# A change to a kernel

A Trainium2 kernel in raw Bass. Each change is traced through the code before it is run; then its result is given, and at the end why.

## The inputs

The reference program's inputs, by name, type and shape:

~~~text
x: float32 [8, 256, 512]
ctx_2048: float32 [8, 256, 512]
L0_attn_Wq: float32 [512, 512]
L0_attn_Wk: float32 [512, 128]
L0_attn_Wv: float32 [512, 128]
L0_attn_Wo: float32 [512, 512]
L0_xattn_Wq: float32 [512, 512]
L0_xattn_bq: float32 [512]
L0_xattn_Wk: float32 [512, 512]
L0_xattn_bk: float32 [512]
L0_xattn_Wv: float32 [512, 512]
L0_xattn_bv: float32 [512]
L0_xattn_Wo: float32 [512, 512]
L0_xattn_bo: float32 [512]
L0_ffn_gate_weight: float32 [64, 512]
L0_ffn_inv_mapping: int32 [8, 8]
L0_ffn_mask_up_W: float32 [8, 512, 8]
L0_ffn_gate_W: float32 [8, 352, 512]
L0_ffn_gate_qa: float32 [8, 8, 8, 512]
L0_ffn_gate_qb: float32 [8, 8, 352, 8]
L0_ffn_gate_scale: float32 [8, 352]
L0_ffn_up_W: float32 [8, 352, 512]
L0_ffn_up_qa: float32 [8, 8, 8, 512]
L0_ffn_up_qb: float32 [8, 8, 352, 8]
L0_ffn_up_scale: float32 [8, 352]
L0_ffn_down_W: float32 [8, 512, 352]
L0_ffn_down_qa: float32 [8, 8, 8, 352]
L0_ffn_down_qb: float32 [8, 8, 512, 8]
L0_ffn_down_scale: float32 [8, 512]
L0_ffn_sh_gate_W: float32 [704, 512]
L0_ffn_sh_up_W: float32 [704, 512]
L0_ffn_sh_down_W: float32 [512, 704]
~~~

## The kernel

This version passes the check below. Parts that the changes do not touch are left out, as marked.

~~~python
from contextlib import ExitStack
import concourse.bass as bass
from concourse import mybir
ALU = mybir.AluOpType
ACT = mybir.ActivationFunctionType
F32, F32R = mybir.dt.float32, mybir.dt.float32r
AX_X = mybir.AxisListType.X
P = 128
B, S, D = 8, 256, 512
T = B * S
NT = T // P
KC = D // P
TB = 512
NB = T // TB
F, K8, R8, I = 8, 8, 8, 352
# ... lines 16 to 24 left out
KV, G, HD = 4, 4, 32
NEG = -1e30
NH = KV * G
# ... lines 28 to 36 left out
        body(b, False, False)
    body(B - 1, False, True)
class Steps:
    def __init__(self, eng, sem, per, turn):
        self.eng, self.sem, self.per, self.turn, self.n = eng, sem, per, turn, 0
    def did(self, instruction):
        instruction.then_inc(self.sem, 1)
        self.n += 1
    def settle(self):
        self.eng.wait_ge(self.sem, self.turn * self.per + self.n)
    def close(self):
        assert self.n == self.per, self.n
def alone(eng, past):
    eng.sem_inc(past, 1)
class Splitter:
    def __init__(self, nc, ctx):
        self.nc = nc
        self.landed = [ctx.enter_context(nc.semaphore(f"weights_landed{n}")) for n in range(4)]
        self.loads = [0] * 4
        self.high, self.low = ctx.enter_context(nc.semaphore("split_high")), ctx.enter_context(nc.semaphore("split_low"))
        self.done = 0
    def split(self, loads, sync=None, gpsimd=None):
        nc, before = self.nc, self.done
        with ExitStack() as ctx:
            raws = [ctx.enter_context(nc.sbuf_tensor(f"land_{hi.tensor.name}", list(hi.shape), F32)) for _, hi, _ in loads]
            block = ctx.enter_context(nc.Block())
            for n in range(len(loads)):
                self.loads[n] += 1
            @block.sync
            def _(sp):
                for n, (src, _, _) in enumerate(loads):
                    sp.dma_start(raws[n][:], src).then_inc(self.landed[n], 16)
                if sync:
                    sync(sp)
            if gpsimd:
                block.gpsimd(gpsimd)
            @block.scalar
            def _(act):
                for n, (_, hi, _) in enumerate(loads):
                    act.wait_ge(self.landed[n], 16 * self.loads[n])
                    nc.scalar.activation(hi, raws[n][:], ACT.Copy).then_inc(self.high, 1)
            @block.vector
            def _(dve):
                for n, (_, hi, lo) in enumerate(loads):
                    dve.wait_ge(self.high, before + n + 1)
                    nc.vector.tensor_tensor(lo, raws[n][:], hi.bitcast(F32), ALU.subtract).then_inc(self.low, 1)
                dve.wait_ge(self.low, before + len(loads))
            self.done += len(loads)
def attention(nc, splitter, A, ident, bo, x2T, xtok):
    with ExitStack() as ctx:
        def sb(name, shape, dt=F32):
            return ctx.enter_context(nc.sbuf_tensor(name, shape, dt))
        def sem(name):
            return ctx.enter_context(nc.semaphore(name))
        WQH, WQL = sb("WQH", [P, KC, D], F32R), sb("WQL", [P, KC, D], F32R)
        WKH, WKL = sb("WKH", [P, KC, P], F32R), sb("WKL", [P, KC, P], F32R)
        WOH, WOL = sb("WOH", [P, G, D], F32R), sb("WOL", [P, G, D], F32R)
        wv = sb("wv_sb", [P, KC, P])
        identR = sb("identR", [P, P], F32R)
        mask_f = sb("mask_f", [P, KV, P + S])
        mask0, mask1 = sb("mask0", [P, KV, P], F32R), sb("mask1", [P, 2, S], F32R)
        xT, x_in = sb("xT_raw", [P, KC, S]), sb("x_raw", [P, 2, D])
        XH, XL = sb("aXH", [P, KC, S], F32R), sb("aXL", [P, KC, S], F32R)
        QH, QL = sb("QH", [P, G, S], F32R), sb("QL", [P, G, S], F32R)
        KH, KL = sb("KH", [P, KV, S], F32R), sb("KL", [P, KV, S], F32R)
        V = sb("V", [P, 2, P])
        p0, p1 = sb("p0", [P, 2, KV, P]), sb("p1", [P, 2, KV, S])
        PT = sb("PT", [P, 2, KV, 3 * P])
        OH, OL = sb("OH", [P, G, S], F32R), sb("OL", [P, G, S], F32R)
        nm, sums, rinv = (sb(n, [P, 2, 8]) for n in ("nm", "sums", "rinv"))
        xs = sb("xs", [P, 2, D])
        st, mv, ve, rstd, half = sb("st", [P, 2, 6]), sb("mv", [P, 2, 2]), sb("ve", [P, 2]), sb("rstd", [P, 2]), sb("half", [P, 2])
        s_ps = [ctx.enter_context(nc.psum_tensor(f"s_ps{i}", [P, 512], F32)) for i in range(3)]
        t_ps = [ctx.enter_context(nc.psum_tensor(f"t_ps{i}", [P, 4, P], F32)) for i in range(3)]
        j_ps = [ctx.enter_context(nc.psum_tensor(f"j_ps{i}", [P, 512], F32)) for i in range(2)]
        l_w, l_x, l_xt = sem("l_w"), sem("l_x"), sem("l_xt")
        consts, const_r, past = sem("consts"), sem("const_r"), sem("past")
        xh_rdy, xl_rdy = sem("a_xh"), sem("a_xl")
        proj_done, hi_rdy, lo_rdy, v_rdy = sem("proj_done"), sem("hi_rdy"), sem("lo_rdy"), sem("v_rdy")
        s_done, max_rdy, exp_done, rinv_rdy, norm_rdy = (sem(n) for n in ("s_done", "max_rdy", "exp_done", "rinv_rdy", "norm_rdy"))
        t_done, pt_act, pt_dve, o_done, oh_rdy, ol_rdy = (sem(n) for n in ("t_done", "pt_act", "pt_dve", "o_done", "oh_rdy", "ol_rdy"))
        wo_done, r_rdy, ve_rdy, rstd_rdy, xs_rdy, xt_done, xt_act, xt_dve, xtok_rdy = (
            sem(n) for n in ("wo_done", "r_rdy", "ve_rdy", "rstd_rdy", "xs_rdy", "xt_done", "xt_act", "xt_dve", "xtok_rdy"))
        dve_steps = sem("dve_steps")
        NPJ = G + 2
        U = 3
        SCALE = HD ** -0.5
        def first_loads(sp):
            sp.dma_start(xT[:], A["xT"][:, :, 0:S]).then_inc(l_xt, 16)
            sp.dma_start(x_in[:], A["x"][0:S, :].rearrange("(i p) n -> p i n", p=P)).then_inc(l_x, 16)
            sp.dma_start(wv[:], A["wv"]).then_inc(l_w, 16)
            sp.dma_start(bo[:], A["xbo"].partition_broadcast(P)).then_inc(l_w, 16)
        def constants(pool):
            nc.gpsimd.memset(mask_f[:], 0.0).then_inc(consts, 1)
            nc.gpsimd.memset(half[:], -0.5).then_inc(consts, 1)
            nc.gpsimd.memset(KH[:].bitcast(F32), 0.0).then_inc(consts, 1)
            nc.gpsimd.memset(KL[:].bitcast(F32), 0.0).then_inc(consts, 1)
            pool.wait_ge(consts, 1)
            nc.gpsimd.affine_select(out=mask_f[:, :, 0:P], in_=mask_f[:, :, 0:P], compare_op=ALU.is_ge, fill=NEG,
                                    base=0, pattern=[[0, KV], [-1, P]], channel_multiplier=1).then_inc(consts, 1)
            nc.gpsimd.affine_select(out=mask_f[:, 0:2, P:P + S], in_=mask_f[:, 0:2, P:P + S], compare_op=ALU.is_ge, fill=NEG,
                                    base=P, pattern=[[0, 2], [-1, S]], channel_multiplier=1).then_inc(consts, 1)
        splitter.split([(A["wk"], WKH[:], WKL[:]), (A["wq"], WQH[:], WQL[:]), (A["wo"], WOH[:], WOL[:])], first_loads, constants)
        block = ctx.enter_context(nc.Block())
        @block.sync
        def _(sp):
            def batch(b, first, last):
                if not last:
                    sp.wait_ge(proj_done, NPJ * (b + 1))
                    alone(sp, past)
                    sp.dma_start(xT[:], A["xT"][:, :, bass.ds((b + 1) * S, S)]).then_inc(l_xt, 16)
                    sp.wait_ge(r_rdy, 2 * (b + 1))
                    alone(sp, past)
                    sp.dma_start(x_in[:], A["x"][bass.ds((b + 1) * S, S), :].rearrange("(i p) n -> p i n", p=P)).then_inc(l_x, 16)
            over_batches(sp, batch)
        @block.gpsimd
        def _(pool):
            pool.wait_ge(l_w, 32)
            def rows_out(b):
                for i in range(2):
                    pool.wait_ge(xs_rdy, 2 * b + i + 1)
                    alone(pool, past)
                    nc.gpsimd.tensor_tensor(xtok[:, bass.ds(2 * b + i, 1), :], xs[:, i:i + 1, :], bo[:].unsqueeze(1),
                                            ALU.add).then_inc(xtok_rdy, 1)
            def batch(b, first, last):
                for g in range(G):
                    u = g % 2
                    pool.wait_ge(rinv_rdy, G * b + g + 1)
                    nc.gpsimd.tensor_tensor(p0[:, u], p0[:, u], rinv[:, u, 0:4].unsqueeze(2).to_broadcast([P, KV, P]), ALU.mult)
                    nc.gpsimd.tensor_tensor(p1[:, u], p1[:, u], rinv[:, u, 4:8].unsqueeze(2).to_broadcast([P, KV, S]),
                                            ALU.mult).then_inc(norm_rdy, 1)
                    if g == 1 and not first:
                        rows_out(b - 1)
                for i in range(2):
                    pool.wait_ge(ve_rdy, 2 * b + i + 1)
                    nc.gpsimd.tensor_tensor(rstd[:, i:i + 1], ve[:, i:i + 1], half[:, i:i + 1], ALU.pow).then_inc(rstd_rdy, 1)
                if last:
                    rows_out(b)
            over_batches(pool, batch)
        @block.scalar
        def _(act):
            copy = lambda out, src: nc.scalar.activation(out, src, ACT.Copy)
            def split_x(b):
                act.wait_ge(l_xt, 16 * (b + 1))
                after(act, proj_done, NPJ * b)
                copy(XH[:], xT[:]).then_inc(xh_rdy, 1)
            def k_high(b):
                act.wait_ge(proj_done, NPJ * b + 1)
                after(act, s_done, U * G * b)
                for kv in range(KV):
                    rows = slice(HD * kv, HD * kv + HD)
                    done = copy(KH[rows, kv, :], s_ps[0][rows, 0:S])
                done.then_inc(hi_rdy, 1)
            def q_high(b, g):
                act.wait_ge(proj_done, NPJ * b + g + 2)
                nc.scalar.activation(QH[:, g, :], s_ps[(g + 1) % 3][:, 0:S], ACT.Copy, scale=SCALE).then_inc(hi_rdy, 1)
            def v_copy(b):
                act.wait_ge(proj_done, NPJ * b + NPJ)
                copy(V[:].rearrange("p i v -> p (i v)"), j_ps[0][:, 0:S]).then_inc(v_rdy, 1)
            def exps(b, g):
                u = g % 2
                for unit, kvs in enumerate(((0, 1, 2, 3), (0, 1), (2, 3))):
                    act.wait_ge(max_rdy, U * (G * b + g) + unit + 1)
                    for kv in kvs:
                        n = kv if unit == 0 else 4 + kv
                        probs, keys = (p0, P) if unit == 0 else (p1, S)
                        at = (kv - kvs[0]) * keys
                        done = nc.scalar.activation(probs[:, u, kv, :], s_ps[unit][:, at:at + keys], ACT.Exp,
                                                    bias=nm[:, u, n:n + 1], accum_out=sums[:, u, n:n + 1])
                    done.then_inc(exp_done, 1)
            def pt_copy(b, g):
                act.wait_ge(t_done, G * b + g + 1)
                copy(PT[:, g % 2, :, 0:P], t_ps[0][:])
                copy(PT[:, g % 2, :, 2 * P:3 * P], t_ps[2][:]).then_inc(pt_act, 1)
            def o_copy(b, g):
                act.wait_ge(o_done, G * b + g + 1)
                copy(OH[:, g, :], j_ps[g % 2][:, 0:S]).then_inc(oh_rdy, 1)
            def features_out(b):
                for i in range(2):
                    act.wait_ge(xt_done, 2 * b + i + 1)
                    alone(act, past)
                    copy(x2T[:, 0:2, bass.ds(b * S + i * P, P)], t_ps[i][:, 0:2, :]).then_inc(xt_act, 1)
            act.wait_ge(consts, 6)
            copy(mask0[:], mask_f[:, :, 0:P]).then_inc(const_r, 1)
            copy(mask1[:], mask_f[:, 0:2, P:P + S]).then_inc(const_r, 1)
            copy(identR[:], ident[:]).then_inc(const_r, 1)
            split_x(0)
            k_high(0)
            for g in range(G):
# ... lines 226 to 257 left out
        def _(dve):
# ... lines 259 to 262 left out
            def k_low(b):
                dve.wait_ge(hi_rdy, (G + 1) * b + 1)
                for kv in range(KV):
                    rows = slice(HD * kv, HD * kv + HD)
                    done = sub(KL[rows, kv, :], s_ps[0][rows, 0:S], KH[rows, kv, :].bitcast(F32))
                done.then_inc(lo_rdy, 1)
            def q_low(b, g):
                dve.wait_ge(hi_rdy, (G + 1) * b + g + 2)
                nc.vector.scalar_tensor_tensor(QL[:, g, :], s_ps[(g + 1) % 3][:, 0:S], SCALE, QH[:, g, :].bitcast(F32),
                                               ALU.mult, ALU.subtract).then_inc(lo_rdy, 1)
            def maximum(b, g, unit):
                u = g % 2
                at, heads = ((0, 4), (4, 2), (6, 2))[unit]
                dve.wait_ge(s_done, U * (G * b + g) + unit + 1)
                nc.vector.tensor_reduce(nm[:, u, at:at + heads], s_ps[unit][:].rearrange("p (v s) -> p v s", v=heads), AX_X,
                                        ALU.max, negate=True).then_inc(max_rdy, 1)
            def reciprocals(b, g):
                u = g % 2
                dve.wait_ge(exp_done, U * (G * b + g + 1))
                nc.vector.reciprocal(rinv[:, u, :], sums[:, u, :]).then_inc(rinv_rdy, 1)
            def pt_copy(b, g):
                dve.wait_ge(t_done, G * b + g + 1)
                nc.vector.tensor_copy(PT[:, g % 2, :, P:2 * P], t_ps[1][:]).then_inc(pt_dve, 1)
            def o_low(b, g):
                dve.wait_ge(oh_rdy, G * b + g + 1)
# ... lines 288 to 293 left out
            def features_out(b):
                for i in range(2):
                    dve.wait_ge(xt_act, 2 * b + i + 1)
                    alone(dve, past)
# ... lines 298 to 300 left out
            for g in range(G):
                q_low(0, g)
            def batch(b, first, last):
                own = Steps(dve, dve_steps, 2 * 2, b)
                def maxima(g):
                    for unit in range(U):
                        maximum(b, g, unit)
                maximum(b, 0, 0)
                if not first:
                    norm_out(b - 1)
                maximum(b, 0, 1)
                maximum(b, 0, 2)
                if not first:
                    features_out(b - 1)
                reciprocals(b, 0)
                maxima(1)
                reciprocals(b, 1)
                pt_copy(b, 0)
                maxima(2)
                if not last:
                    split_x(b + 1)
                reciprocals(b, 2)
                o_low(b, 0)
                pt_copy(b, 1)
                maxima(3)
                reciprocals(b, 3)
                o_low(b, 1)
                pt_copy(b, 2)
                if not last:
                    k_low(b + 1)
                o_low(b, 2)
                if not last:
                    q_low(b + 1, 0)
                    q_low(b + 1, 1)
                pt_copy(b, 3)
                if not last:
                    q_low(b + 1, 2)
                    q_low(b + 1, 3)
                o_low(b, 3)
                dve.wait_ge(l_x, 16 * (b + 1))
                after(dve, xtok_rdy, 2 * b)
                for i in range(2):
                    dve.wait_ge(wo_done, 2 * b + i + 1)
                    nc.vector.tensor_tensor(xs[:, i, :], j_ps[i][:], x_in[:, i, :], ALU.add).then_inc(r_rdy, 1)
                    dve.wait_ge(r_rdy, 2 * b + i + 1)
                    own.did(nc.vector.bn_stats(st[:, i, :], xs[:, i, :]))
                    own.settle()
                    alone(dve, past)
                    own.did(nc.vector.bn_aggr(mv[:, i, :], st[:, i, :]))
                    own.settle()
                    nc.vector.tensor_scalar(ve[:, i:i + 1], mv[:, i, 1:2], EPS, None, ALU.add).then_inc(ve_rdy, 1)
                own.close()
                if last:
                    norm_out(b)
                    features_out(b)
            over_batches(dve, batch)
        @block.tensor
        def _(pe):
            mm = nc.tensor.matmul
            def three(out, wh, wl, xh, xl, first, last):
                mm(out, wh, xh, start=first, stop=False)
                mm(out, wh, xl, start=False, stop=False)
                return mm(out, wl, xh, start=False, stop=last)
            def keys(b):
                pe.wait_ge(xl_rdy, b + 1)
                after(pe, exp_done, U * (G * b - 1) + 1 if not isinstance(b, int) or b else 0)
                for k in range(KC):
                    done = three(s_ps[0][:, 0:S], WKH[:, k, :], WKL[:, k, :], XH[:, k, :], XL[:, k, :], k == 0, k == KC - 1)
                done.then_inc(proj_done, 1)
            def queries(b, g):
                if g < 2:
                    after(pe, exp_done, U * (G * b - 1) + g + 2 if not isinstance(b, int) or b else 0)
                else:
                    pe.wait_ge(lo_rdy, (G + 1) * b + g - 1)
                for k in range(KC):
                    c = slice(g * P, (g + 1) * P)
                    done = three(s_ps[(g + 1) % 3][:, 0:S], WQH[:, k, c], WQL[:, k, c], XH[:, k, :], XL[:, k, :], k == 0, k == KC - 1)
                done.then_inc(proj_done, 1)
            def vals(b):
                after(pe, r_rdy, 2 * b - 1)
                for i in range(2):
                    for k in range(KC):
                        done = mm(j_ps[0][:, i * P:(i + 1) * P], xT[:, k, i * P:(i + 1) * P], wv[:, k, :],
# ... lines 384 to 399 stand in the diff
                after(pe, pt_act, G * b + g)
                after(pe, pt_dve, G * b + g)
                if g == 0:
                    after(pe, xt_dve, 2 * b)
                for kv in range(KV):
                    nc.tensor.transpose(t_ps[0][:, kv, :], p0[:, u, kv, :], ident[:])
                    nc.tensor.transpose(t_ps[1][:, kv, :], p1[:, u, kv, 0:P], ident[:])
                    done = nc.tensor.transpose(t_ps[2][:, kv, :], p1[:, u, kv, P:S], ident[:])
                done.then_inc(t_done, 1)
            def values(b, g):
                u = g % 2
                pe.wait_ge(pt_act, G * b + g + 1)
                pe.wait_ge(pt_dve, G * b + g + 1)
                if g == 0:
                    pe.wait_ge(v_rdy, b + 1)
                if g < 2:
                    after(pe, r_rdy, 2 * b)
                else:
                    pe.wait_ge(ol_rdy, G * b + g - 1)
                for kv in range(KV):
                    mm(j_ps[g % 2][HD * kv:HD * kv + HD, 0:S], V[:, 0, HD * kv:HD * kv + HD], PT[:, u, kv, 0:S],
                       start=True, stop=False)
                for kv in range(KV):
                    done = mm(j_ps[g % 2][HD * kv:HD * kv + HD, P:S], V[:, 1, HD * kv:HD * kv + HD], PT[:, u, kv, S:S + P],
                              start=False, stop=True)
                done.then_inc(o_done, 1)
            def outputs(b):
                for i in range(2):
                    for g in range(G):
                        t = slice(i * P, (i + 1) * P)
                        if i == 0:
                            pe.wait_ge(ol_rdy, G * b + g + 1)
                        done = three(j_ps[i][:], OH[:, g, t], OL[:, g, t], WOH[:, g, :], WOL[:, g, :], g == 0, g == G - 1)
                    done.then_inc(wo_done, 1)
            def turn_rows(b):
                pe.wait_ge(pt_act, G * (b + 1))
                pe.wait_ge(pt_dve, G * (b + 1))
                for i in range(2):
                    pe.wait_ge(xs_rdy, 2 * b + i + 1)
                    for c in range(KC):
                        done = nc.tensor.transpose(t_ps[i][:, c, :], xs[:, i, c * P:(c + 1) * P], ident[:])
                    done.then_inc(xt_done, 1)
            pe.wait_ge(l_w, 32)
            pe.wait_ge(const_r, 3)
            keys(0)
            for g in range(G):
                queries(0, g)
            def batch(b, first, last):
                scores(b, 0)
                if not first:
                    turn_rows(b - 1)
                scores(b, 1)
                vals(b)
                turn(b, 0)
                scores(b, 2)
                values(b, 0)
                turn(b, 1)
                scores(b, 3)
                values(b, 1)
                turn(b, 2)
                if last:
                    values(b, 2)
                    turn(b, 3)
                    values(b, 3)
                else:
                    keys(b + 1)
                    values(b, 2)
                    queries(b + 1, 0)
                    queries(b + 1, 1)
                    turn(b, 3)
                    queries(b + 1, 2)
                    queries(b + 1, 3)
                    values(b, 3)
                outputs(b)
                if last:
                    turn_rows(b)
            over_batches(pe, batch)
def cross(nc, splitter, A, ident, x2T, xtok):
    with ExitStack() as ctx:
        def sb(name, shape, dt=F32):
            return ctx.enter_context(nc.sbuf_tensor(name, shape, dt))
        def sem(name):
            return ctx.enter_context(nc.semaphore(name))
# ... lines 483 to 487 left out
        apart_f, apart, identR = sb("apart_f", [P, 8, 2, NH]), sb("apart", [P, 8, 2, NH], F32R), sb("xidentR", [P, P], F32R)
        PB = sb("pb", [P, 32, 4, 2 * NH])
        l_c, l_b, consts, const_r = sem("l_c"), sem("l_b"), sem("x_consts"), sem("x_const_r")
# ... lines 491 to 511 left out
        VR, VT = sb("vr", [P, 2, NH, HD]), sb("xVT", [P, 32, HD])
        pr = sb("pr", [P, 4, 8, 32])
        top, sums, rinv = (sb("x" + n, [P, 4, 8]) for n in ("top", "sums", "rinv"))
# ... lines 515 to 520 left out
        past = sem("x_past")
        ch_rdy, cl_rdy, xh_rdy, xl_rdy = sem("x_ch"), sem("x_cl"), sem("x_xh"), sem("x_xl")
        proj_done, kt_rdy, vr_rdy, qt_rdy = sem("x_proj"), sem("x_kt"), sem("x_vr"), sem("x_qt")
        kb_rdy, vb_rdy, qb_rdy = sem("x_kb"), sem("x_vb"), sem("x_qb")
        s_done, max_rdy, sub_rdy, exp_done, sum_rdy, rinv_rdy, norm_rdy = (
            sem("x_" + n) for n in ("s_done", "max_rdy", "sub_rdy", "exp_done", "sum_rdy", "rinv_rdy", "norm_rdy"))
        vt_rdy, pb_rdy, o_done, oh_rdy, ol_rdy = (sem("x_" + n) for n in ("vt_rdy", "pb_rdy", "o_done", "oh_rdy", "ol_rdy"))
        wo_done, r_rdy, ve_rdy, rstd_rdy, xs_rdy, xt_done, xt_rdy, xtok_rdy = (
            sem("x_" + n) for n in ("wo_done", "r_rdy", "ve_rdy", "rstd_rdy", "xs_rdy", "xt_done", "xt_rdy", "xtok_rdy"))
        dve_steps = sem("x_dve_steps")
# ... lines 531 to 541 left out
        def _(sp):
            def context(b):
                sp.wait_ge(cl_rdy, b)
                alone(sp, past)
# ... lines 546 to 551 left out
        def _(pool):
# ... lines 553 to 562 left out
            def divide(b, w):
                pool.wait_ge(rinv_rdy, 2 * b + w + 1)
                part = slice(2 * w, 2 * w + 2)
# ... lines 566 to 570 left out
            def rows_out(b, i):
                pool.wait_ge(xs_rdy, 2 * b + i + 1)
                alone(pool, past)
# ... lines 574 to 605 left out
        def _(act):
# ... lines 607 to 611 left out
            def x_high(b):
                after(act, proj_done, NPJ * b)
                if not isinstance(b, int):
                    alone(act, past)
# ... lines 616 to 620 left out
            def exps(b, w):
                act.wait_ge(sub_rdy, 2 * b + w + 1)
                nc.scalar.activation(pr[:, 2 * w:2 * w + 2], pr[:, 2 * w:2 * w + 2], ACT.Exp).then_inc(exp_done, 1)
# ... lines 624 to 628 left out
            def features_out(b, i):
                act.wait_ge(xt_done, 2 * b + i + 1)
                alone(act, past)
# ... lines 632 to 634 left out
            copy(identR[:], ident[:]).then_inc(const_r, 1)
# ... lines 636 to 661 left out
        def _(dve):
# ... lines 663 to 666 left out
            def x_low(b):
                dve.wait_ge(xh_rdy, b + 1)
                if not isinstance(b, int):
                    alone(dve, past)
                sub(XL[:], x2T[:, :, bass.ds(b * S, S)], XH[:].bitcast(F32)).then_inc(xl_rdy, 1)
            def keys_turned(b, s):
                dve.wait_ge(proj_done, NPJ * b + s + 1)
                after(dve, s_done, b)
                nc.vector.transpose(TK[:, s], j_ps[s][:].rearrange("p (h d) -> p h d", h=NH)).then_inc(kt_rdy, 1)
            def queries_turned(b, s):
                dve.wait_ge(proj_done, NPJ * b + 4 + s + 1)
                after(dve, s_done, b)
# ... lines 679 to 683 left out
            def less_maxima(b, w):
                part = slice(2 * w, 2 * w + 2)
                dve.wait_ge(s_done, b + 1)
# ... lines 687 to 689 left out
            def reciprocals(b, w):
                part = slice(2 * w, 2 * w + 2)
                dve.wait_ge(exp_done, 2 * b + w + 1)
# ... lines 693 to 695 left out
            def probs_turned(b, w):
                dve.wait_ge(norm_rdy, 2 * b + w + 1)
                for g in range(4):
                    rows = slice(32 * g, 32 * g + 32)
                    done = nc.vector.transpose(PB[rows, 16 * w:16 * w + 16, g, :],
                                               pr[rows, 2 * w:2 * w + 2].rearrange("p k m h -> p (k m) h"))
# ... lines 702 to 707 left out
            def residual(b, i, own):
# ... lines 709 to 716 left out
                alone(dve, past)
# ... lines 718 to 733 left out
            def batch(b, first, last):
                own = Steps(dve, dve_steps, 4, b)
# ... lines 736 to 766 left out
        def _(pe):
            mm = nc.tensor.matmul
            def three(out, wh, wl, xh, xl, first, last):
                mm(out, wh, xh, start=first, stop=False)
                mm(out, wh, xl, start=False, stop=False)
                return mm(out, wl, xh, start=False, stop=last)
            def project(b, n):
# ... lines 774 to 780 left out
                elif n == 2:
                    after(pe, qt_rdy, 2 * b)
                elif n < 5:
# ... lines 784 to 788 left out
                t = slice(s * P, (s + 1) * P)
                for k in range(KC):
                    done = three(j_ps[n % 3][:], xh[:, k, t], xl[:, k, t], WH[w][:, k, :], WL[w][:, k, :], k == 0, k == KC - 1)
                done.then_inc(proj_done, 1)
            def scores(b):
                after(pe, sub_rdy, 2 * b)
                for k in range(4):
                    mm(so_ps[:, k, 0:S], identR[:], apart[:].rearrange("p m u h -> p (m u h)"), start=True, stop=False,
                       skip_group_check=True)
                pe.wait_ge(kb_rdy, 2 * (b + 1))
                pe.wait_ge(qb_rdy, 2 * (b + 1))
                alone(pe, past)
                for m in range(8):
                    for n in range(4):
                        for g in range(4):
                            k, rows = (n + g) % 4, slice(32 * g, 32 * g + 32)
                            done = mm(so_ps[rows, k, 32 * m:32 * m + 32], TQ[rows, :, :, 8 * k + m].rearrange("p s h -> p (s h)"),
                                      TK[rows, :, :, 8 * k + m].rearrange("p s h -> p (s h)"), start=False, stop=True,
                                      skip_group_check=True)
                done.then_inc(s_done, 1)
            def values(b):
# ... lines 810 to 812 left out
                alone(pe, past)
                for k in range(4):
                    for m in range(8):
                        t = 8 * k + m
                        for j in range(4):
                            out = so_ps[32 * j:32 * j + 32, k, S:2 * S].rearrange("p (x m) -> p x m", m=8)[:, :, m]
                            probs = PB[:, t].rearrange("p g (x j) -> p x g j", j=4)[:, :, :, j]
                            done = mm(out, VT[:, t, :], probs, start=True, stop=True, skip_group_check=True)
                done.then_inc(o_done, 1)
            def outputs(b, i, projected):
# ... lines 823 to 827 left out
                for k in range(KC):
                    done = three(j_ps[i][:], OH[:, i, k, :], OL[:, i, k, :], WOH[:, k, :], WOL[:, k, :], k == 0, k == KC - 1)
# ... lines 830 to 859 left out
class Landing:
    def __init__(self, nc, ctx, A):
        self.nc, self.A = nc, A
        self.gu = [ctx.enter_context(nc.sbuf_tensor(f"gu_raw{j}", [P, KC, 2, M], F32)) for j, M in enumerate(ITILES)]
# ... lines 864 to 867 left out
        at, M = KC * 2 * P * j, ITILES[j]
# ... lines 869 to 878 left out
def experts(nc, A, landing, ident, x2T, xtok, scal, soft_f, soft_hl):
    F32, F32R = mybir.dt.float32, mybir.dt.float32r
    with ExitStack() as ctx:
        def sb(name, shape, dt=F32):
            return ctx.enter_context(nc.sbuf_tensor(name, shape, dt))
        def sem(name):
            return ctx.enter_context(nc.semaphore(name))
        MUS = sb("MUS", [72, D], F32R)
        QAH, QAL = sb("QAH", [P, KC, P], F32R), sb("QAL", [P, KC, P], F32R)
        GUH = [sb(f"GUH{j}", [P, KC, 2, M], F32R) for j, M in enumerate(ITILES)]
        GUL = [sb(f"GUL{j}", [P, KC, 2, M], F32R) for j, M in enumerate(ITILES)]
# ... lines 890 to 905 left out
        with ExitStack() as router:
            def rt(name, shape, dt=F32):
                return router.enter_context(nc.sbuf_tensor(name, shape, dt))
# ... lines 909 to 927 left out
        l_mu, l_qa, l_qb, l_qd, l_db = (sem(n) for n in ("l_mu", "l_qa", "l_qb", "l_qd", "l_db"))
        l_wrep, l_ws = [sem(f"l_wrep{b}") for b in range(2)], [sem(f"l_ws{b}") for b in range(2)]
        qb_scaled, db_scaled = sem("qb_scaled"), sem("db_scaled")
        gu_hi, dw_hi, lr_hi = sem("gu_hi"), sem("dw_hi"), sem("lr_hi")
        w_gu, w_dw, w_mu, w_qa, w_qb, w_qd, w_db = (sem(n) for n in ("w_gu", "w_dw", "w_mu", "w_qa", "w_qb", "w_qd", "w_db"))
        pool_consts = sem("pool_consts")
        xe_done, qa_done, gu_done, qd_done, y_done = (sem(n) for n in ("xe_done", "qa_done", "gu_done", "qd_done", "y_done"))
        xe_rdy, xh_rdy, xl_rdy = sem("xe_rdy"), sem("xh_rdy"), sem("xl_rdy")
        low_rdy, gu2_hi, gu2_rdy, d_hi, d_rdy = (sem(n) for n in ("low_rdy", "gu2_hi", "gu2_rdy", "d_hi", "d_rdy"))
        lowd_rdy, lowd_sum, qd_read = sem("lowd_rdy"), sem("lowd_sum"), sem("qd_read")
        silu_rdy, h_rdy, hh_rdy, hl_rdy, y_added, sf_rdy = (sem(n) for n in ("silu_rdy", "h_rdy", "hh_rdy", "hl_rdy", "y_added", "sf_rdy"))
        stats, ve_rdy, rstd_rdy, out_rdy, stored = (sem("f_" + n) for n in ("stats", "ve_rdy", "rstd_rdy", "out_rdy", "stored"))
        l_gate, l_inv, gate_hi, gate_lo = (sem(n) for n in ("l_gate", "l_inv", "gate_hi", "gate_lo"))
        lg_done, lg_rdy, tok_done, tok_rdy = (sem("g_" + n) for n in ("lg_done", "lg_rdy", "tok_done", "tok_rdy"))
        ex_rdy, soft_e, wd_rdy, wdT_done, wdT_rdy, flat_done, flat_rdy = (
            sem("g_" + n) for n in ("ex_rdy", "soft_e", "wd_rdy", "wdT_done", "wdT_rdy", "flat_done", "flat_rdy"))
        z_rdy, z_exp, soft_rdy, sT_done, sT_rdy, sh_rdy, sl_rdy, soft_stored, g_steps = (
            sem("g_" + n) for n in ("z_rdy", "z_exp", "soft_rdy", "sT_done", "sT_rdy", "sh_rdy", "sl_rdy", "soft_stored", "steps"))
# ... lines 946 to 962 left out
        def _(sp):
# ... lines 964 to 990 left out
            def store_soft(h):
                toks = slice(h * 2 * TB, (h + 1) * 2 * TB)
# ... lines 993 to 1062 left out
        def _(act):
# ... lines 1064 to 1118 left out
            def body(e, routed, nxt):
                f = e - 2
                for tb in range(NB):
# ... lines 1122 to 1137 left out
                    for j, M in enumerate(ITILES):
# ... lines 1139 to 1187 left out
        def _(dve):
# ... lines 1189 to 1304 left out
            def body(e, routed, nxt):
# ... lines 1306 to 1309 left out
                for tb in range(NB):
# ... lines 1311 to 1339 left out
                    for j, M in enumerate(ITILES):
# ... lines 1341 to 1418 left out
        def _(pe):
            mm = nc.tensor.matmul
            def three(out, wh, wl, xh, xl, first, last):
                mm(out, wh, xh, start=first, stop=False)
                mm(out, wh, xl, start=False, stop=False)
                return mm(out, wl, xh, start=False, stop=last)
            def logits(tb):
                if tb == 0:
                    pe.wait_ge(gate_lo, 1)
                elif tb < NB - 1:
# ... lines 1429 to 1431 left out
                for k in range(KC):
                    for n, (w, x) in enumerate(((GH, XH), (GH, XL), (GL, XH), (GL, XL))):
                        last = mm(qa_ps[0:E, :], w[:, k, :], x[:, k, :], start=(k == 0 and n == 0), stop=(k == KC - 1 and n == 3))
# ... lines 1435 to 1445 left out
            def picked_turned(h, b):
# ... lines 1447 to 1449 left out
                elif b == 0:
# ... lines 1451 to 1454 left out
            def mapped(h):
# ... lines 1456 to 1460 left out
                for i in range(HN):
                    last = mm(qd_ps[:, i * E:(i + 1) * E], tT[:, i // 4, i % 4 * P:(i % 4 + 1) * P], sel[:], start=True, stop=True)
                last.then_inc(flat_done, 1)
            def soft_turned(h, b):
# ... lines 1465 to 1467 left out
                elif b == 0:
# ... lines 1469 to 1488 left out
            def XE(f, tb, at, k, routed):
# ... lines 1490 to 1492 left out
                mm(xe_ps(k, at, routed)[:], MUS[:, k * P:(k + 1) * P], ws[:, tb % 2, :],
                   start=True, stop=True).then_inc(xe_done, 1)
            def body(e, routed, nxt):
                f = e - 2
                for tb in range(NB):
# ... lines 1498 to 1501 left out
                    if routed:
# ... lines 1503 to 1508 left out
                        for k in range(KC):
                            last = three(qa_ps[:], QAH[:, k, :], QAL[:, k, :], XH[:, k, :], XL[:, k, :], k == 0, k == KC - 1)
# ... lines 1511 to 1513 left out
                    for j, M in enumerate(ITILES):
# ... lines 1515 to 1519 left out
                        for c in range(2):
                            for k in range(KC):
                                last = three(pair[b][c][0:M, :], GUH[j][:, k, c, :], GUL[j][:, k, c, :],
                                             XH[:, k, :], XL[:, k, :], k == 0, k == KC - 1 and not routed)
                        if routed:
# ... lines 1525 to 1527 left out
                            cols = slice(j * P, j * P + M)
                            for c, S2 in ((0, G2), (1, U2)):
                                mm(pair[b][c][0:M, :], QBH[:, c, cols], S2[:], start=False, stop=False)
                                last = mm(pair[b][c][0:M, :], QBL[:, c, cols], S2[:], start=False, stop=True)
# ... lines 1532 to 1538 left out
                    def down(i, js, first=False, stop=False):
                        out = rows_ps(i, routed)[:]
                        t = slice(i * P, (i + 1) * P)
                        if first and not routed:
                            after(pe, y_added, 4 * s + i - 1)
                        elif first and routed:
# ... lines 1545 to 1547 left out
                        for j in js:
                            M = ITILES[j]
                            pe.wait_ge(hl_rdy, NI * s + j + 1)
                            last = three(out, HH[0:M, j, t], HL[0:M, j, t], DWH[0:M, j, :], DWL[0:M, j, :],
                                         first and j == js[0], stop and j == js[-1])
                        return last
                    def tail(i):
                        t = slice(i * P, (i + 1) * P)
                        return three(rows_ps(i, True)[:], HH[:, NI - 1, t], HL[:, NI - 1, t], DWH[:, NI - 1, :], DWL[:, NI - 1, :], False, False)
                    def down_low(i):
                        t = slice(i * P, (i + 1) * P)
                        mm(rows_ps(i, True)[:], DL[:, t], DBB[:], start=False, stop=True).then_inc(y_done, 1)
# ... lines 1560 to 1565 left out
                    if routed:
# ... lines 1567 to 1571 left out
                        elif isinstance(n, int) and n == 0:
                            pe.wait_ge(flat_rdy, 2)
                        for j, M in enumerate(ITILES):
                            pe.wait_ge(hl_rdy, NI * s + j + 1)
                            mm(qd_ps[:], QD[0:M, j, :], HH[0:M, j, :], start=j == 0, stop=False)
                            last = mm(qd_ps[:], QD[0:M, j, :], HL[0:M, j, :], start=False, stop=j == NI - 1)
# ... lines 1578 to 1628 left out
def lay_out(inputs):
# ... lines 1630 to 1634 left out
    out = {
# ... lines 1636 to 1638 left out
        "wq": by_chunk(a["L0_attn_Wq"].reshape(D, KV, G, HD).transpose(0, 2, 1, 3).reshape(D, D)),
        "wk": by_chunk(a["L0_attn_Wk"]),
        "wv": by_chunk(a["L0_attn_Wv"]),
        "wo": by_chunk(a["L0_attn_Wo"].reshape(KV, G, HD, D).transpose(1, 0, 2, 3).reshape(D, D)),
        "xbqk": np.stack([a["L0_xattn_b" + n].reshape(NH, HD) for n in "qk"]).transpose(2, 0, 1),
# ... lines 1644 to 1653 left out
    out["gu"] = np.concatenate([pair[..., j * P:j * P + m].reshape(2 + F, P, -1) for j, m in enumerate(ITILES)], axis=2)
# ... lines 1655 to 1673 left out
~~~

## The check

Each version is built for the chip and then run in the instruction-level simulator with its race detector on. The run must end, and the outputs must be finite and agree with the reference within bounds. A version can fail by a data race, a semaphore race, a deadlock, NaN or inf, wrong values, a read of memory that it has not written, or a refusal by the build. The simulator fills memory that was never written with NaN and refuses most reads of bytes that still belong to an earlier tile. The race detector takes semaphore waits and drains, with what follows from them, as order. Queue order serves between TensorE's matmuls and transposes, except in the row-tile case below; on another engine it does not order a compute instruction's write after an earlier compute instruction's read, whatever the distance. It also counts as data races, when nothing orders them, two engines on one PSUM bank and 32-partition quadrant, reads included; two matmuls from different row tiles of one tiling mode into one bank and quadrant; and two Pool instructions in which different Q7 cores both read or both write the same 16 partitions, the cores being counted from each operand's start partition. A wait on an engine's compute instruction covers its earlier compute instructions. Most reads of SBUF or PSUM bytes last written under another tensor's name are refused, padding included.

## Change 1, to the kernel above

~~~diff
--- before.py
+++ after.py
@@ -384,16 +384,25 @@
                                   start=(k == 0), stop=(k == KC - 1), skip_group_check=True)
                 done.then_inc(proj_done, 1)
             def scores(b, g):
-                for unit, i, kv, keys, m in ((0, 0, slice(0, 4), slice(0, P), mask0), (1, 1, slice(0, 2), slice(0, S), mask1),
-                                             (2, 1, slice(2, 4), slice(0, S), mask1)):
-                    if g >= 1:
-                        pe.wait_ge(exp_done, U * (G * b + g - 1) + unit + 1)
-                    elif unit == 0:
-                        pe.wait_ge(lo_rdy, (G + 1) * (b + 1))
-                    q = slice(i * P, (i + 1) * P)
-                    out = s_ps[unit][:].rearrange("p (v s) -> p v s", v=4 if unit == 0 else 2)
-                    three(out, QH[:, g, q], QL[:, g, q], KH[:, kv, keys], KL[:, kv, keys], True, False)
-                    mm(out, identR[:], m[:], start=False, stop=True).then_inc(s_done, 1)
+                def late(first_kv):
+                    alone(pe, past)
+                    for n, (Q, K) in enumerate(((QH, KH), (QL, KH), (QH, KL))):
+                        for kv in (first_kv, first_kv + 2):
+                            rows = slice(HD * kv, HD * kv + HD)
+                            mm(s_ps[1 + kv // 2][:, kv % 2 * S:(kv % 2 + 1) * S], Q[rows, g, P:S], K[rows, kv, :],
+                               start=n == 0, stop=False, skip_group_check=True)
+                if g >= 1:
+                    pe.wait_ge(exp_done, U * (G * b + g - 1) + U)
+                else:
+                    pe.wait_ge(lo_rdy, (G + 1) * (b + 1))
+                late(0)
+                out = s_ps[0][:].rearrange("p (v s) -> p v s", v=4)
+                three(out, QH[:, g, 0:P], QL[:, g, 0:P], KH[:, :, 0:P], KL[:, :, 0:P], True, False)
+                mm(out, identR[:], mask0[:], start=False, stop=True).then_inc(s_done, 1)
+                late(1)
+                for unit in (1, 2):
+                    mm(s_ps[unit][:].rearrange("p (v s) -> p v s", v=2), identR[:], mask1[:], start=False, stop=True,
+                       skip_group_check=True).then_inc(s_done, 1)
             def turn(b, g):
                 u = g % 2
                 pe.wait_ge(norm_rdy, G * b + g + 1)
~~~

### Trace

1. The diff has one hunk, inside `scores(b, g)`.
   - The loop over `(unit, i, kv, keys, m)` goes. It made three K=128 matmuls plus a mask matmul per unit, with a wait on `exp_done` per unit.
   - A helper `late(first_kv)` comes. It calls `alone(pe, past)`, then makes six matmuls on 32-row slices of `QH/QL/KH/KL` into `s_ps[1]` and `s_ps[2]`, with `start=n == 0`.
   - One wait replaces the per-unit waits: `exp_done` at `U * (G * b + g - 1) + U` for g >= 1, `lo_rdy` for g == 0.
   - The order becomes `late(0)`, unit 0 into `s_ps[0]` with its mask, `late(1)`, then the masks of units 1 and 2. `s_done` still rises three times.

2. Waits. The old waits for g >= 1 were `U*(G*b+g-1)+1`, `+2` and `+3`; the new one is `+3`, the strongest of them. For b=0, g=1 it is `exp_done >= 3`. `exps(0, 0)` raises `exp_done` to 3 after `max_rdy` 1, 2 and 3. Those need `s_done` 1, 2 and 3 from `scores(0, 0)`, which is earlier on the PE queue. For b=0, g=3 the value is 9, which `exps(0, 2)` supplies after `scores(0, 2)`, also earlier. Nothing printed makes a cycle. For g == 0 the wait `lo_rdy >= 5*(b+1)` is unchanged and now stands before every write of the three banks.

3. Does the new wait free the banks? `exps` reads `s_ps[unit]` on ScalarE and itself waits on `max_rdy`, which VectorE's `tensor_reduce` posts after reading the same bank. `exp_done` at the third unit therefore covers both readers of all three banks. For g == 0, `q_low` and `k_low` raise `lo_rdy` after reading `s_ps`. They run behind `hi_rdy`, so ScalarE's reads are covered too.

4. `s_done` order. Unit 0's mask matmul raises it first, then the loop `for unit in (1, 2)` raises it for banks 1 and 2. `maximum` waits for `U*(G*b+g)+unit+1`, so the number each unit waits for still belongs to its own bank. While VectorE reads `s_ps[0]`, the rest of `scores` writes only banks 1 and 2.

5. Operands. `Q[rows, g, P:S]` is 32 partitions by 128 columns, and `K[rows, kv, :]` is 32 by 256. The output is 128 partitions by 256 fp32. Row starts are 0, 32, 64 and 96, which are legal row-tile positions. Both operands are float32r. The `KH` block at rows of `kv` is exactly what `k_high` writes, and `QH` carries head kv of group g in the same rows, so the contraction equals the old one without the zero padding. `KL` and `QL` come from `k_low` and `q_low`, covered by `lo_rdy`. No unwritten byte is read.

6. Row tiles. `late(0)` uses row tile 0 into `s_ps[1]` and row tile 2 into `s_ps[2]`, so they are in different banks. `late(1)` uses row tile 1 into `s_ps[1]` and row tile 3 into `s_ps[2]`. Is row tile 0 against row tile 1 in bank 1, all quadrants, a conflict? Four matmuls over all 128 rows on `s_ps[0]` stand between them. The detector's rule excepts only row tiles of one tiling mode, and queue order serves between TensorE instructions of the full array and a row tile. Tile 0 is therefore ordered before the full matmuls, and those before tile 1. The mask matmuls after `late(1)` span all rows too, and separate it from the next group's `late(0)`. Some doubt remains about whether the detector carries this order through; the stated rule gives it.

7. `alone(pe, past)` is `sem_inc(past, 1)`. No printed line waits on `past`, so it adds neither an ordering nor a race visible here. Each engine increments it without any clear.

8. Accumulation flags. `s_ps[1]` is `[P, 512]` F32, 2048 bytes, exactly one bank. Its halves are columns 0:256 for kv 0 and 256:512 for kv 1. The Trainium skill's PSUM page states that a starting matmul clears the written bits of the whole 2 KiB bank over the quadrants it writes, not just its own columns, and leaves the data. Run for b=0, g=0, bank 1:
   - `late(0)`, n=0, kv 0: `start=True`, 128 output partitions. Bits of the whole bank clear, then columns 0:256 are written and their bits set.
   - n=1 and n=2, kv 0: bits are set, so they add. Columns 0:256 now hold the full scores of kv 0.
   - `late(1)`, n=0, kv 1: `start=True` again in the same bank and all four quadrants. All bits clear, those of columns 0:256 included. Columns 256:512 are written and set.
   - n=1 and n=2, kv 1 add into 256:512.
   - The mask matmul, `start=False`, covers columns 0:512. On 256:512 it adds. On 0:256 the bits are clear, so it overwrites.

9. Is the bit of columns 0:256 set again by anything before the mask? Between `late(1)`'s start and the bank-1 mask, only kv 1 in columns 256:512 and kv 3 in bank 2 are written. No line sets it. Bank 2 goes the same way: kv 2's scores in columns 0:256 are lost when kv 3 starts. `skip_group_check=True` on these matmuls silences the group check.

10. Result. For kv 0 and kv 2, rows of the second query tile, the scores become `mask1` alone: 0 where allowed and -1e30 elsewhere. `maximum` gives 0, the exponentials are 1 or 0, and the sum is at least 129, so everything stays finite. The attention of half the kv heads is uniform over the allowed keys for these queries. This repeats for every b and g, middle and last alike. The old code started once per bank with all heads in a single matmul, so it never lost bits.

11. Unit 0: `three(..., True, False)` starts once on `s_ps[0]`, writes all 512 columns, and the mask adds. It is sound.

12. Weighing. The loss of scores in banks 1 and 2 is certain on every schedule, raises no error, and yields finite wrong attention for 8 of 16 head pairs on half the tokens. The only rival is a row-tile conflict between `late(0)` and `late(1)`, which the full-array matmuls between them should order. The forecast is finite outputs that miss the reference.

Verdict before the run: it gives wrong values (chance of passing: 4 in 100).

### Result

The version failed with a data race.

~~~text
PsumBankConflict: PSUM bank conflict (core 0): PE WRITE(s_ps1) and the earlier PE WRITE(s_ps1) both use PSUM bank 1, partitions 0-31, and nothing orders them: the earlier instruction is PE instruction #65 and engine PE is only synchronized with PE instructions through #60. PSUM collision: two Tensor Engine matmuls from different row tiles (stationary operands at SBUF partitions 0 and 32, tiling mode 32x128) write the same PSUM bank quadrant (partitions 0-127 and 0-127) without ordering. The PE array runs different row tiles of one tiling mode concurrently; on trn2 this is NRT error 1004 (PSUM_COLLISION) at 4 or more fp32 columns per matmul and silently wrong sums at 1-2 columns.
Prior Instruction I-1086 :  PE Matmult out=[dt.float32@s_ps1_set:[[512, 128], [1, 256]]] in=[dt.float32r@KL_set:[[1024, 32], [1, 256]], dt.float32r@QH_set+128:[[1024, 32], [1, 128]]] start_tensor_calc=False stop_tensor_calc=False tile_size=(32, 128) tile_position=(0, 0) 
Current Instruction I-1093 :  PE Matmult out=[dt.float32@s_ps1_set+256:[[512, 128], [1, 256]]] in=[dt.float32r@KH_set+33024:[[1024, 32], [1, 256]], dt.float32r@QH_set+32896:[[1024, 32], [1, 128]]] start_tensor_calc=True stop_tensor_calc=False tile_size=(32, 128) tile_position=(32, 0) 
~~~

## Trying a fix

Step 6 called this pair ordered; the run refutes it. The prior write I-1086, PE #65, is `late(0)`'s fifth matmul: `KL` with `QH`, row tile 0, `s_ps[1]` columns 0:256. The current I-1093 is `late(1)`'s first: `KH` offset 33024 = 32*1024 + 256, hence kv 1, row tile 32, columns 256:512. PE is synchronized only through #60, just before `late(0)`. The full-array matmuls between them supply no completion order. Bank 2 has the same pair, tiles 64 and 96. A wait on unit 0's `s_done` increment covers all of `late(0)` and keeps the two concurrent tiles of each `late`. The current line also shows start_tensor_calc=True: `start=n == 0` clears the whole bank's bits again, the value fault of steps 8 and 9. Only `late(0)` may start a bank.

~~~diff
--- before.py
+++ after.py
@@ -391,5 +391,5 @@
                             rows = slice(HD * kv, HD * kv + HD)
                             mm(s_ps[1 + kv // 2][:, kv % 2 * S:(kv % 2 + 1) * S], Q[rows, g, P:S], K[rows, kv, :],
-                               start=n == 0, stop=False, skip_group_check=True)
+                               start=first_kv == 0 and n == 0, stop=False, skip_group_check=True)
                 if g >= 1:
                     pe.wait_ge(exp_done, U * (G * b + g - 1) + U)
@@ -400,4 +400,5 @@
                 three(out, QH[:, g, 0:P], QL[:, g, 0:P], KH[:, :, 0:P], KL[:, :, 0:P], True, False)
                 mm(out, identR[:], mask0[:], start=False, stop=True).then_inc(s_done, 1)
+                pe.wait_ge(s_done, U * (G * b + g) + 1)
                 late(1)
                 for unit in (1, 2):
~~~

Before `scores(b, g)` the count of `s_done` is U * (G * b + g), and the unit 0 mask adds one, so the new wait is met by an earlier PE instruction and cannot deadlock. Later increments follow it. `late(1)` finds the bits of columns 256:512 clear and overwrites them; the masks then add everywhere. The next `late(0)` is behind `exp_done` or `lo_rdy`. What remains is a bound or a detector rule for row tiles not visible here, a small risk. Chance of passing: 90 in 100.

The patched version passed the check.

The run confirms that the wait and the single start per bank together give a race-free version with right values; neither hunk was tested alone, and the version was not run on a chip. The patch cures the fault. Its wait also covers the four `s_ps[0]` matmuls, which is more than the named pair needs. "Only `late(0)` may start a bank" is too wide: unit 0, `keys` and `queries` start banks too.

## Why change 1 failed

Queue order does not serve between two matmuls from different row tiles of one tiling mode that write one PSUM bank and quadrant. The check and the message say so, and the Trainium skill's PSUM page likewise leaves that synchronization to software. Before the change every matmul of `scores` contracted all 128 rows, so no two row tiles met in a bank.

The start flag has its own rule, which step 8 gives: a start clears the written bits of the whole bank in the quadrants written, so of two groups that share them and are open at once only the first issued may start. A group that is complete keeps its data when a later group starts.

Harm on a chip from the named pair is unclear: the message names error 1004, but the skill's TensorE page says matmuls start and complete in program order, and four full-array matmuls intervene.

The trace in hindsight. Step 6 went wrong. It found the right pair, then closed it with "Tile 0 is therefore ordered before the full matmuls, and those before tile 1." That carried queue order through full-array matmuls from one row tile to another, which the check does not accept. The only wait in `scores` came before `late(0)`. Step 6 gave the same false reason for the next group's `late(0)`, that the mask matmuls "separate it"; what orders that pair is the `exp_done` or `lo_rdy` wait at the head of `scores`. Step 12 repeated the error by saying that the full-array matmuls "should order" the conflict.

Steps 8 to 10 describe a second fault that the code and the PSUM page support. The run of the change stopped before any value comparison, so its effect was not run. The patched version does not have it: in `scores` it starts banks 1 and 2 only when `first_kv == 0 and n == 0`.

To carry over. When a full-array matmul is split into row tiles, list every pair of different row tiles of one tiling mode that write one PSUM bank and quadrant, and look for a completion wait between them; full-array matmuls in between did not count as order here.
